# A change to a kernel

A Trainium2 kernel in raw Bass. Each change is traced through the code before it is run; then its result is given, and at the end why.

## The inputs

From the reference program:

~~~python
kernel_name = 'mk_vit_tower_d2_tok_img768_r4_a18938'
~~~

The reference program's inputs, by name, type and shape:

~~~text
x: float32 [64, 96, 96, 3]
L0_tok_gamma: float32 [3840]
L0_tok_beta: float32 [3840]
L0_tok_W: float32 [3840, 192]
L0_tok_b: float32 [192]
L0_attn_W_qkv: float32 [12, 16, 48]
L0_attn_b_qkv: float32 [12, 48]
L0_attn_W_out: float32 [192, 192]
L0_attn_b_out: float32 [192]
L0_ffn_qkv_w: float32 [192, 2304]
L0_ffn_qkv_b: float32 [2304]
L0_ffn_q_norm_w: float32 [64]
L0_ffn_q_norm_b: float32 [64]
L0_ffn_k_norm_w: float32 [64]
L0_ffn_k_norm_b: float32 [64]
L0_ffn_wg_w: float32 [192, 10]
L0_ffn_wg0_w: float32 [192, 2]
L0_ffn_wg1_w: float32 [192, 2]
L0_ffn_proj_w: float32 [768, 192]
L0_ffn_proj_b: float32 [192]
L1_attn_w_qkv: float32 [2304, 192]
L1_attn_w_out: float32 [192, 768]
L1_attn_b_out: float32 [192]
L1_attn_scale: float32 [12]
L1_ffn_w1: float32 [12, 192]
L1_ffn_w2: float32 [3072, 12]
L1_ffn_w_mfc: float32 [3072, 192]
L1_ffn_w_proj: float32 [192, 3072]
~~~

## The kernel

This version passes the check below. Parts that the changes do not touch are left out, as marked.

~~~python
from contextlib import ExitStack
import numpy as np
import concourse.bass as bass
from concourse import mybir
F32 = mybir.dt.float32
F32R = mybir.dt.float32r
BF16 = mybir.dt.bfloat16
U32 = mybir.dt.uint32
ALU = mybir.AluOpType
ACT = mybir.ActivationFunctionType
AX = mybir.AxisListType
IMAGES, SIDE, CHANNELS, PATCH = 64, 96, 3, 16
DIM, HEADS = 192, 12
# ... lines 14 to 16 left out
GT = GROUP_IMAGES * TOKENS
# ... lines 18 to 21 left out
GROUPS = 22
# ... lines 23 to 34 left out
GATES = 14
# ... lines 36 to 39 left out
def build_in(nc, ins, out, ctx):
# ... lines 41 to 65 left out
    v_bias = fixed("v_bias", [GT, 384])
# ... lines 67 to 71 left out
    QC = 2304 + GATES
# ... lines 73 to 80 left out
    bank = [ctx.enter_context(nc.psum_tensor(f"bank{i}", [128, 512], F32)) for i in range(8)]
    loaded = {n: sem("ld_" + n) for n in ("const", "wB", "small", "rawC", "rawD", "tokw", "tokx0", "tokx1",
                                            "ffn", "rawU", "wdn")}
    done = {n: sem("done_" + n) for n in ("A", "B", "C", "D", "E1", "E2")}
# ... lines 85 to 92 left out
    B = Attention("B", shared, weights=wB, qk_bias=qk_bias, v_bias=v_bias, wout=oB, bias=out_bias[0:1, 0, :],
# ... lines 94 to 101 left out
    def _(sp):
# ... lines 103 to 105 left out
        for dst, name in ((wB[:, :, :, :], "wB"), (qk_bias[:, :], "qk_bias"), (v_bias[:, :], "v_bias")):
# ... lines 107 to 113 left out
        phase_end(sp, "B")
# ... lines 115 to 121 left out
    def _(pe):
# ... lines 123 to 128 left out
        B.tensor(pe)
        phase_end(pe, "B")
# ... lines 131 to 140 left out
    def _(act):
# ... lines 142 to 145 left out
        B.scalar(act, beside=prep.scalar)
        phase_end(act, "B")
# ... lines 148 to 157 left out
    def _(dve):
# ... lines 159 to 165 left out
        B.vector(dve, beside=prep.vector)
        phase_end(dve, "B")
# ... lines 168 to 177 left out
    def _(pool):
# ... lines 179 to 181 left out
        phase_end(pool, "B")
# ... lines 183 to 189 left out
def phase_tokenizer(nc, ctx, sem, plan, bank, h, ident, ones, loaded, weights_at):
# ... lines 191 to 207 left out
    s_xn, s_T, s_Tev, s_out, s_h = (sem("A_" + n) for n in ("xn", "T", "Tev", "out", "h"))
# ... lines 209 to 230 left out
    def vector(dve):
# ... lines 232 to 257 left out
        def evacuate(c):
            for j in range(CHUNK_GROUPS):
                n = c * CHUNK_GROUPS + j
                dve.wait_ge(s_out, n + 1)
                dve.tensor_tensor(h[:, n, :], obank[n % 2][0:GT, 0:DIM], bias_bc[:, :], ALU.add).then_inc(s_h, 1)
        for k in range(SHIFTS):
            for t in range(KT):
# ... lines 265 to 267 left out
                else:
                    dve.wait_ge(s_w, (k - 1) * KT + t + 1)
                    dve.scalar_tensor_tensor(out=wtok[:, t, :], in0=w5[:, k, t, :], scalar=scale,
                                             in1=wtok[:, t, :], op0=ALU.mult, op1=ALU.add).then_inc(s_w, 1)
# ... lines 272 to 282 left out
    def scalar(act):
        for c in range(CHUNKS):
# ... lines 285 to 296 left out
            act.activation(sums[:, 4, :], sums[:, 3, :], ACT.Exp, scale=-0.5).then_inc(s_rstd, 1)
            for w in range(PER_SIDE):
                for q in range(3):
# ... lines 300 to 303 left out
                    act.copy(xT[:, 3 * q:3 * q + 3, :, w],
                             tbank[n % 4][0:GT, 0:3 * GT].rearrange("p (t n) -> p t n", t=3)).then_inc(s_Tev, 1)
    def gpsimd(pool):
        for c in range(CHUNKS):
            pool.wait_ge(s_rstd, c + 1)
            for w in range(PER_SIDE):
# ... lines 310 to 312 left out
                pool.tensor_scalar(as_window(xn[n % 3]), window(xraw[c % 2], w), sums[:, 1, w:w + 1],
                                   sums[:, 4, w:w + 1], ALU.add, ALU.mult).then_inc(s_xn, 1)
    def tensor(pe):
# ... lines 316 to 325 left out
        for c in range(CHUNKS):
            for w in range(PER_SIDE):
                m = c * PER_SIDE + w
                pe.wait_ge(s_xn, m + 1)
                for q in range(3):
# ... lines 331 to 333 left out
                    for t in range(3):
                        mm = pe.transpose(tbank[n % 4][0:GT, t * GT:(t + 1) * GT],
                                          xn[m % 3][:, (3 * q + t) * GT:(3 * q + t + 1) * GT], ident[0:GT, 0:GT])
                    mm.then_inc(s_T, 1)
            pe.wait_ge(s_Tev, 3 * PER_SIDE * (c + 1))
            for j in range(CHUNK_GROUPS):
# ... lines 340 to 343 left out
                for t in range(KT):
                    mm = pe.matmul(obank[n % 2][0:GT, 0:DIM],
                                   xT[:, t, rows * j:rows * (j + 1), :].rearrange("p a b -> p (a b)"),
                                   wtok[:, t, :], start=(t == 0), stop=(t == KT - 1))
                mm.then_inc(s_out, 1)
    p.load, p.vector, p.scalar, p.gpsimd, p.tensor = load, vector, scalar, gpsimd, tensor
    return p
def weight_prep(nc, sem, plan, loaded, splitC, splitD):
# ... lines 352 to 360 left out
    s_mean, s_centred, s_hi, s_lo, s_zero = (sem("W_" + n) for n in ("mean", "centred", "hi", "lo", "zero"))
# ... lines 362 to 374 left out
    def vector(dve, g):
# ... lines 376 to 378 left out
        t, lo, hi = centred[n]
        v = t[lo:hi, 0:1536].rearrange("p (a d) -> p a d", d=64)
        if g % 2 == 0:
            dve.wait_ge(loaded["rawC"], 80)
            dve.tensor_reduce(mean[lo:hi, n, :], v, AX.X, ALU.add).then_inc(s_mean, 1)
        else:
            dve.wait_ge(s_mean, n + 1)
            m = mean[lo:hi, n, :].unsqueeze(2).to_broadcast([hi - lo, 24, 64])
            dve.scalar_tensor_tensor(out=v, in0=m, scalar=-1.0 / 64, in1=v, op0=ALU.mult, op1=ALU.add)\
               .then_inc(s_centred, 1)
    def scalar(act, g):
        if g == 5:
            act.wait_ge(s_centred, 1)
            act.copy(splitC[0][:, :], raw0[:, :]).then_inc(s_hi, 1)
        if g == 7:
            act.wait_ge(s_centred, 2)
            act.copy(splitC[2][:, :], raw1[:, :]).then_inc(s_hi, 1)
        if g == 8:
            act.wait_ge(s_centred, 3)
            act.wait_ge(s_zero2, 1)
            act.copy(splitC[3][64:65, :], rawb[64:65, :]).then_inc(s_hi, 1)
        if g == 9:
            act.copy(splitC[3][96:97, :], rawb[96:97, :]).then_inc(s_hi, 1)
        if g == 15:
            act.wait_ge(loaded["rawD"], 48)
            act.copy(splitD[0][:, :], raw0[:, 0:QD]).then_inc(s_hi, 1)
        if g == 16:
            act.copy(splitD[2][:, :], raw1[:, 0:QD]).then_inc(s_hi, 1)
# ... lines 407 to 429 left out
def nth(g, per, k):
    return g * per + k + 1
def after(eng, s, count):
    if count > 0:
        eng.wait_ge(s, count)
def attention_buffers(plan, limit):
    class Buf:
        pass
    b = Buf()
    two = range(2)
    b.stats = [plan(f"t_stats{s}", [GT, 6]) for s in two]
    b.mv = [plan(f"t_mv{s}", [GT, 2]) for s in two]
    b.logv = [plan(f"t_logv{s}", [GT, 1]) for s in two]
    b.rstd = [plan(f"t_rstd{s}", [GT, 1]) for s in two]
    b.xf = [plan(f"t_xf{s}", [GT, 256]) for s in two]
    b.xb = [plan(f"t_xb{s}", [LO, 3, GT]) for s in two]
    b.xt = [plan(f"t_xt{s}", [128, 2, GT]) for s in two]
    b.xh = [plan(f"t_xh{s}", [128, 2, GT], F32R) for s in two]
# ... lines 448 to 460 stand in the diff
    b.rsum = plan("t_rsum", [GT, HEADS])
    b.rinv = plan("t_rinv", [GT, HEADS])
    b.gate = [plan(f"t_gate{s}", [GT, HEADS]) for s in two]
    b.g = [plan(f"t_g{s}", [GT, 16]) for s in two]
    b.g10 = [plan(f"t_g10{s}", [GT, 16]) for s in two]
    b.top = [plan(f"t_top{s}", [GT, 8]) for s in two]
    b.pick = [plan(f"t_pick{s}", [GT, 8]) for s in two]
    b.gone = [plan(f"t_gone{s}", [GT, 16]) for s in two]
    b.gs = [plan(f"t_gs{s}", [GT, 16]) for s in two]
    assert plan.at <= limit, (plan.at, limit)
    return b
class Attention:
    gate_ops = 19
    def __init__(self, kind, buf, weights, wout, bias, nc, sem, bank, h, ident, ones, owner, other,
                 qk_affine=None, head_scale=None, qk_bias=None, v_bias=None):
        self.kind, self.b, self.w, self.wout, self.bias = kind, buf, weights, wout, bias
        self.h, self.ident, self.ones, self.owner, self.other = h, ident, ones, owner, other
        self.qk_affine, self.head_scale, self.qk_bias, self.v_bias = qk_affine, head_scale, qk_bias, v_bias
        self.qbank, self.sbank, self.tbank = bank[0:2], bank[2:4], bank[4:6]
        self.pv = bank[6:8]
        small = kind == "B"
        self.rows = 32 if small else 64
        self.per_tile = 128 // self.rows
# ... lines 484 to 492 stand in the diff
        self.pv_split = [3] if small else [4, 2]
        names = ("stats mv log rstd xf T Tev xh xl Q Qev sq ss norm qn S max exp rinv rg pn PV PVev "
                 "O h gate_d gate_a init").split()
        absent = {"B": "xh xl sq ss norm qn rg gate_d gate_a", "C": "", "D": "rg gate_d gate_a"}[kind].split()
        self.s = {n: sem(f"{kind}_{n}") for n in names if n not in absent}
        self.xf_ops = 1 if small else 2
        self.inits = {"B": 1, "C": 11, "D": 1}[kind]
    def turned(self, what, g, n=0):
        return self.turns.index((what, g, n)) + 1 if g >= 0 else 0
    def turn_bank(self, what, g, n=0):
        return self.tbank[self.turns.index((what, g, n)) % 2]
    def head(self, m):
        c, n = divmod(m, 3)
        return c + 4 * n if self.per_tile == 4 else c % 2 + 2 * (n + 3 * (c // 2))
    def slot(self, hd):
        return [self.head(m) for m in range(HEADS)].index(hd)
    def head_rows(self, hd):
        lo = self.rows * (hd % self.per_tile)
        return lo, lo + self.rows
    def vector(self, dve, beside=None):
        s, b, kind = self.s, self.b, self.kind
# ... lines 514 to 518 left out
        def norm_apply(g):
# ... lines 520 to 522 left out
            after(dve, s["Tev"], self.turned("x", g - 2))
            dve.tensor_scalar(b.xf[k][:, 0:DIM], x, b.mv[k][:, 0:1], b.rstd[k][:, 0:1],
                              ALU.subtract, ALU.mult).then_inc(s["xf"], 1)
            if kind != "B":
                dve.tensor_scalar(b.xf[k][:, DIM:256], x[:, 128:DIM], b.mv[k][:, 0:1], b.rstd[k][:, 0:1],
                                  ALU.subtract, ALU.mult).then_inc(s["xf"], 1)
        def split_hi(g):
            k = g % 2
            after(dve, s["Tev"], self.turned("x", g))
            after(dve, s["Q"], nth(g - 2, self.q_per, self.q_per - 1))
            dve.tensor_copy(b.xh[k][:, :, :], b.xt[k][:, :, :]).then_inc(s["xh"], 1)
            dve.tensor_copy(b.xe[k][0:LO, :], b.xt[k][0:LO, 1, :]).then_inc(s["xh"], 1)
        def squares_sum(g, m):
# ... lines 536 to 538 left out
            if kind == "C":
                dve.tensor_reduce(b.ss[k][:, 12 * m:12 * m + 12], v.rearrange("p (a d) -> p a d", d=64),
                                  AX.X, ALU.add).then_inc(s["ss"], 1)
            else:
                dve.tensor_reduce(b.ss[k][:, 64 * m:64 * m + 64], v.rearrange("p (a d) -> p d a", d=64),
                                  AX.X, ALU.add).then_inc(s["ss"], 1)
# ... lines 545 to 547 left out
        def normalise(g, m):
            k = g % 2
            v = b.raw[k][:, 768 * m:768 * m + 768].rearrange("p (a d) -> p a d", d=64)
            if kind == "C":
                after(dve, s["norm"], nth(g, 4, 2 * m + 1))
                r = b.rn[k][:, 12 * m:12 * m + 12].unsqueeze(2).to_broadcast([GT, 12, 64])
            else:
                after(dve, s["norm"], nth(g, 8, 4 * m + 3))
                r = b.rn[k][:, 64 * m:64 * m + 64].unsqueeze(1).to_broadcast([GT, 12, 64])
            dve.tensor_tensor(v, v, r, ALU.mult).then_inc(s["qn"], 1)
        def row_max(g, c):
            after(dve, s["S"], nth(g, 4, c))
            dve.tensor_reduce(b.nmax[:, 3 * c:3 * c + 3],
                              self.sbank[c % 2][0:GT, 0:3 * GT].rearrange("p (a n) -> p a n", n=GT),
                              AX.X, ALU.max, negate=True).then_inc(s["max"], 1)
        def weigh(g, c):
            k = g % 2
            sl = slice(3 * c, 3 * c + 3)
            first = self.head(3 * c)
            heads = slice(first, first + 2 * self.per_tile + 1, self.per_tile)
            after(dve, s["exp"], nth(g, 12, 3 * c + 2))
            dve.reciprocal(b.rinv[:, sl], b.rsum[:, sl]).then_inc(s["rinv"], 1)
            after(dve, s["rinv"], nth(g, 4, c))
            if kind == "C":
                if c == 0:
                    after(dve, s["gate_d"], nth(g, self.gate_ops, self.gate_ops - 1))
# ... lines 574 to 580 stand in the diff
            x = self.h[:, g, :]
# ... lines 582 to 595 stand in the diff
                n[0] += 1
                if needed:
                    after(dve, s["gate_d"], nth(g, self.gate_ops, n[0] - 1))
            after(dve, s["Qev"], nth(g, self.q_per, 5))
            step(dve.tensor_reduce(gs[:, 0:1], logits[:, 0:10], AX.X, ALU.max), False)
            step(dve.tensor_reduce(gs[:, 1:3], pair(logits[:, 10:14]), AX.X, ALU.max))
            step(dve.tensor_scalar(gv[:, 0:10], logits[:, 0:10], gs[:, 0:1], None, ALU.subtract), False)
            step(dve.tensor_tensor(pair(gv[:, 10:14]), pair(logits[:, 10:14]),
                                   gs[:, 1:3].unsqueeze(2).to_broadcast([GT, 2, 2]), ALU.subtract))
            after(dve, s["gate_a"], nth(g, 1, 0))
            step(dve.tensor_reduce(gs[:, 0:1], gv[:, 0:10], AX.X, ALU.add), False)
            step(dve.tensor_reduce(gs[:, 1:3], pair(gv[:, 10:14]), AX.X, ALU.add))
            step(dve.reciprocal(gs[:, 3:6], gs[:, 0:3]))
            step(dve.tensor_scalar(g10[:, 0:10], gv[:, 0:10], gs[:, 3:4], None, ALU.mult), False)
            step(dve.tensor_tensor(pair(gv[:, 10:14]), pair(gv[:, 10:14]),
                                   gs[:, 4:6].unsqueeze(2).to_broadcast([GT, 2, 2]), ALU.mult))
            step(dve.max(b.top[k][:, :], g10[:, :]))
# ... lines 613 to 617 left out
            step(dve.tensor_reduce(gs[:, 6:7], gv[:, 0:10], AX.X, ALU.add))
# ... lines 619 to 623 left out
            assert n[0] == self.gate_ops
        if kind == "B":
# ... lines 626 to 645 left out
        norm_apply(1)
        if kind == "B":
            values_in(0)
        else:
            for n in range(2):
                split_hi(n)
            for m in range(2):
                squares_sum(0, m)
                normalise(0, m)
            if kind == "C":
                gates(0)
        for g in range(GROUPS):
            more, more2 = g + 1 < GROUPS, g + 2 < GROUPS
            row_max(g, 0)
            if more2:
                norm_apply(g + 2)
            row_max(g, 1)
# ... lines 663 to 687 stand in the diff
                beside(dve, g)
        residual(GROUPS - 1)
    def gpsimd(self, pool):
        s, b = self.s, self.b
        def squares(g, m):
            k = g % 2
            after(pool, s["Qev"], nth(g, self.q_per, 2 * m + 1))
            if self.kind == "C":
                after(pool, s["ss"], nth(g - 1, 2, m))
            else:
                after(pool, s["ss"], nth(g - 1, 4, 2 * m))
            if g == 0 or m == 1:
                after(pool, s["xl"], nth(min(g + 1, GROUPS - 1), 2, 1))
            v = b.raw[k][:, 768 * m:768 * m + 768]
            pool.tensor_tensor(b.sq[:, 768 * m:768 * m + 768], v, v, ALU.mult).then_inc(s["sq"], 1)
        def split_lo(g):
            k = g % 2
# ... lines 705 to 718 left out
        for g in range(GROUPS):
            if g + 1 < GROUPS:
                squares(g + 1, 0)
            if g + 2 < GROUPS:
                split_lo(g + 2)
            if g + 1 < GROUPS:
                squares(g + 1, 1)
    def scalar(self, act, beside=None):
        s, b, kind = self.s, self.b, self.kind
        def norm_root(g):
# ... lines 729 to 732 left out
            act.activation(b.rstd[k][:, :], b.logv[k][:, :], ACT.Exp, scale=-0.5).then_inc(s["rstd"], 1)
        def copy_x(g):
            k = g % 2
            after(act, s["T"], self.turned("x", g))
            t = self.turn_bank("x", g)
            if kind == "B":
                act.copy(b.xb[k][:, :, :], t[0:LO, 0:3 * GT].rearrange("p (a n) -> p a n", a=3)).then_inc(s["Tev"], 1)
            else:
                after(act, s["xl"], nth(g - 2, 2, 1))
                after(act, s["xh"], nth(g - 2, 2, 1))
                act.copy(b.xt[k][:, :, :], t[:, 0:2 * GT].rearrange("p (a n) -> p a n", a=2)).then_inc(s["Tev"], 1)
        def copy_chunk(g, c):
            k = g % 2
            after(act, s["Q"], nth(g, self.q_per, c))
            src = self.qbank[c % 2]
            if c < 4:
                if c == 0:
                    after(act, s["T"], self.turned("qk", g - 2, self.qk_uses - 1))
# ... lines 751 to 761 stand in the diff
                after(act, s["ss"], nth(g, 2, m))
                sl = slice(12 * m, 12 * m + 12)
                act.activation(b.lg[k][:, sl], b.ss[k][:, sl], ACT.Ln, bias=1e-5, scale=1.0 / 64).then_inc(s["norm"], 1)
                after(act, s["norm"], nth(g, 4, 2 * m))
                act.activation(b.rn[k][:, sl], b.lg[k][:, sl], ACT.Exp, scale=-0.5).then_inc(s["norm"], 1)
            else:
                after(act, s["ss"], nth(g, 4, 2 * m + 1))
                sl = slice(64 * m, 64 * m + 64)
                act.activation(b.lg[k][:, sl], b.ss[k][:, sl], ACT.Ln).then_inc(s["norm"], 1)
                after(act, s["norm"], nth(g, 8, 4 * m))
                act.activation(b.rn[k][:, sl], b.lg[k][:, sl], ACT.Exp, scale=0.5).then_inc(s["norm"], 1)
                after(act, s["norm"], nth(g, 8, 4 * m + 1))
                act.activation(b.lg[k][:, sl], b.rn[k][:, sl], ACT.Ln, bias=1e-8).then_inc(s["norm"], 1)
                after(act, s["norm"], nth(g, 8, 4 * m + 2))
                act.activation(b.rn[k][:, sl], b.lg[k][:, sl], ACT.Exp, scale=-0.5).then_inc(s["norm"], 1)
        def copy_qk(g, u):
            after(act, s["T"], self.turned("qk", g, u))
            if u == 0:
                after(act, s["S"], nth(g - 1, 4, 3))
            src = self.turn_bank("qk", g, u)[:, 0:3 * GT].rearrange("p (a n) -> p a n", a=3)
            dst = b.qkT[:, 3 * u:3 * u + 3, :]
            is_q = u < self.qk_uses // 2
            if kind == "B":
                for t in range(3):
                    ins = act.activation(dst[:, t, :], src[:, t, :], ACT.Identity,
                                         scale=float(DIM) ** -0.5 if is_q else 1.0,
                                         bias=self.qk_bias[:, 3 * u + t:3 * u + t + 1])
            elif kind == "C":
                n = 0 if is_q else 2
                ins = act.activation(dst, src, ACT.Identity, scale=self.qk_affine[:, n:n + 1],
                                     bias=self.qk_affine[:, n + 1:n + 2])
            elif is_q:
                for t in range(3):
                    ins = act.activation(dst[:, t, :], src[:, t, :], ACT.Copy,
                                         scale=self.head_scale[:, 6 + 3 * u + t:6 + 3 * u + t + 1])
            else:
                ins = act.copy(dst, src)
            ins.then_inc(s["Tev"], 1)
# ... lines 800 to 809 stand in the diff
            if c == 0:
                after(act, s["PV"], nth(g - 1, len(self.pv_split), len(self.pv_split) - 1))
            src = self.turn_bank("p", g, c)[0:GT, 0:4 * GT]
            act.copy(b.pT[:, 4 * c:4 * c + 4, :], src.rearrange("p (a n) -> p a n", a=4)).then_inc(s["Tev"], 1)
        def copy_o(g, n):
            w, t0 = self.pv_split[n], 4 * n
            after(act, s["PV"], nth(g, len(self.pv_split), n))
            if n == 0:
                after(act, s["O"], nth(g - 1, 1, 0))
            act.copy(b.oT[:, t0:t0 + w, :], self.pv[n][:, 0:w * GT].rearrange("p (a n) -> p a n", a=w))\
               .then_inc(s["PVev"], 1)
        def gate_exp(g):
            k = g % 2
            after(act, s["gate_d"], nth(g, self.gate_ops, 3))
            act.activation(b.g[k][:, 0:GATES], b.g[k][:, 0:GATES], ACT.Exp).then_inc(s["gate_a"], 1)
        act.wait_ge(s["init"], self.inits)
        for n in range(3):
            norm_root(n)
        for n in range(2):
            copy_x(n)
        if kind != "B":
            for c in range(6):
# ... lines 832 to 870 stand in the diff
                gate_exp(g + 1)
            if beside:
                beside(act, g)
    def tensor(self, pe):
        s, b, kind = self.s, self.b, self.kind
        I = self.ident
        def turn_x(g):
            k = g % 2
            t = self.turn_bank("x", g)
            after(pe, s["xf"], nth(g, self.xf_ops, self.xf_ops - 1))
            after(pe, s["Tev"], self.turned("x", g) - 2)
            w = 64 if kind == "B" else 128
            for n in range(3 if kind == "B" else 2):
                mm = pe.transpose(t[0:w, n * GT:(n + 1) * GT], b.xf[k][:, w * n:w * (n + 1)], I[0:GT, 0:GT])
            mm.then_inc(s["T"], 1)
        def project(g, c):
            k = g % 2
            dst = self.qbank[(self.q_per * g + c) % 2]
            after(pe, s["Qev"], nth(g, self.q_per, c) - 2)
            if kind == "B":
                after(pe, s["Tev"], self.turned("x", g))
                for t in range(3):
                    mm = pe.matmul(dst[0:GT, 128 * t:128 * t + 128], b.xb[k][:, t, :], self.w[:, t, 2, :],
                                   start=True, stop=True)
                mm.then_inc(s["Q"], 1)
                return
            if c == 0:
                after(pe, s["xh"], nth(g, 2, 1))
                after(pe, s["xl"], nth(g, 2, 1))
            n = 384 + (GATES if kind == "C" and c == 5 else 0)
            cols = slice(384 * c, 384 * c + n)
            o = dst[0:GT, 0:n]
            hi, lo, hi2, lo2 = self.w
            last = 97 if kind == "C" else LO
            pe.matmul(o, b.xh[k][:, 0, :], hi[:, cols], start=True, stop=False)
            pe.matmul(o, b.xh[k][:, 0, :], lo[:, cols], start=False, stop=False)
            pe.matmul(o, b.xl[k][:, :], hi[:, cols], start=False, stop=False)
            pe.matmul(o, b.xh[k][:, 1, :], hi2[:, cols], start=False, stop=False)
            pe.matmul(o, b.xe[k][0:last, :], lo2[:, cols], start=False, stop=True).then_inc(s["Q"], 1)
        def turn_qk(g, u):
            k = g % 2
            bank = self.turn_bank("qk", g, u)
            after(pe, s["Tev"], self.turned("qk", g, u) - 2)
            if kind == "B":
                after(pe, s["Tev"], self.turned("x", g))
            else:
                after(pe, s["qn"], nth(g, 2, u // 2))
            for n in range(3):
                o = bank[:, n * GT:(n + 1) * GT]
                if kind == "B":
                    mm = pe.matmul(o, self.w[:, n, u, :], b.xb[k][:, n, :], start=True, stop=True)
                else:
                    mm = pe.transpose(o, b.raw[k][:, 128 * (3 * u + n):128 * (3 * u + n + 1)], I[0:GT, 0:GT])
            mm.then_inc(s["T"], 1)
        def scores(g, c):
            o = self.sbank[c % 2]
            after(pe, s["exp"], nth(g, 12, 3 * c - 1) - 3)
            after(pe, s["Tev"], self.turned("qk", g, self.qk_uses - 1))
            lo, hi = self.head_rows(self.head(3 * c))
            pe.matmul(o[0:GT, 0:3 * GT], self.owner[lo:lo + GROUP_IMAGES, :], self.other[lo:lo + GROUP_IMAGES, :],
                      start=True, stop=True, skip_group_check=True)
            for n in range(3):
                t = self.head(3 * c + n) // self.per_tile
                mm = pe.matmul(o[0:GT, n * GT:(n + 1) * GT], b.qkT[lo:hi, t, :], b.qkT[lo:hi, self.tiles + t, :],
                               start=False, stop=True, skip_group_check=True)
            mm.then_inc(s["S"], 1)
        def turn_p(g, c):
            t = self.turn_bank("p", g, c)
# ... lines 939 to 945 stand in the diff
            per = len(self.pv_split)
            after(pe, s["PVev"], nth(g - 1, per, n))
            after(pe, s["Tev"], self.turned("p", g, 2))
            after(pe, s["Qev"], nth(g, self.q_per, self.q_per - 1))
            for t in range(self.pv_split[n]):
# ... lines 951 to 957 stand in the diff
            after(pe, s["PVev"], nth(g, len(self.pv_split), len(self.pv_split) - 1))
            after(pe, s["h"], nth(g - 1, 1, 0))
            o = self.pv[1][0:GT, 256:256 + DIM]
            for t in range(self.tiles):
                pe.matmul(o, b.oT[:, t, :], self.wout[:, t, :], start=(t == 0), stop=False)
            pe.matmul(o, self.ones[0:1, 0:GT], self.bias, start=False, stop=True).then_inc(s["O"], 1)
        for n in range(2):
            turn_x(n)
        after(pe, s["init"], self.inits)
        for c in range(self.q_per):
# ... lines 968 to 1006 stand in the diff
    BITS = 30
    UNIT = 4
    UNITS = [UNIT] * (GROUPS // UNIT) + ([GROUPS % UNIT] if GROUPS % UNIT else [])
    def __init__(self, nc, sem, plan, bank, h, ident, ones, loaded, top):
        self.h, self.ident, self.bank, self.loaded = h, ident, bank, loaded
        two = range(2)
        self.stats = [plan(f"f_stats{s}", [GT, 6]) for s in two]
        self.mv = [plan(f"f_mv{s}", [GT, 2]) for s in two]
        self.logv = [plan(f"f_logv{s}", [GT, 1]) for s in two]
        self.rstd = [plan(f"f_rstd{s}", [GT, 1]) for s in two]
        self.xf = [plan(f"f_xf{s}", [GT, 256]) for s in two]
        self.xt = [plan(f"f_xt{s}", [128, 2, GT]) for s in two]
        self.xh = plan("f_xh", [128, 2, self.NT], F32R)
        self.xl = plan("f_xl", [128, self.NT], F32R)
        self.pooled = plan("f_pooled", [128, 2, self.NI])
        self.wu = [plan(f"f_wu{n}", [128 if n < 3 else LO, HID], F32R) for n in range(4)]
# ... lines 1023 to 1029 left out
        self.raw = [plan(f"f_raw{n}", [128, HID]) for n in two]
# ... lines 1031 to 1037 left out
        names = ("stats mv log rstd xf T Tev xh xl pool c1 c1s ck max nmax exp rsum rinv p init cand count step "
# ... lines 1039 to 1050 left out
    def vector_norm(self, dve):
# ... lines 1052 to 1057 left out
        def apply(g):
            k = g % 2
            dve.wait_ge(s["rstd"], g + 1)
            if g >= 2:
                dve.wait_ge(s["T"], g - 1)
# ... lines 1063 to 1066 left out
        def split(g):
# ... lines 1068 to 1070 left out
            dve.tensor_reduce(self.pooled[:, :, 3 * g:3 * g + 3],
                              self.xt[k][:, :, :].rearrange("p a (m n) -> p a m n", n=TOKENS), AX.X, ALU.add)\
# ... lines 1073 to 1076 left out
        for g in range(GROUPS):
            if g + 2 < GROUPS:
                stats(g + 2)
            if g + 1 < GROUPS:
                apply(g + 1)
            split(g)
    def scalar_norm(self, act):
        s = self.s
        for g in range(GROUPS + 1):
            if g < GROUPS:
# ... lines 1087 to 1090 left out
                act.activation(self.rstd[k][:, :], self.logv[k][:, :], ACT.Exp, scale=-0.5).then_inc(s["rstd"], 1)
            if g:
                m = g - 1
                act.wait_ge(s["T"], m + 1)
# ... lines 1095 to 1097 left out
                act.copy(self.xt[m % 2][:, :, :], self.bank[m % 2][:, 0:2 * GT].rearrange("p (a n) -> p a n", a=2))\
                   .then_inc(s["Tev"], 1)
        act.wait_ge(self.loaded["rawU"], 48)
        act.copy(self.wu[0][:, :], self.raw[0][:, :]).then_inc(s["whi"], 1)
        act.copy(self.wu[2][:, :], self.raw[1][:, :]).then_inc(s["whi"], 1)
    def gpsimd_norm(self, pool):
        s = self.s
        for g in range(GROUPS):
# ... lines 1106 to 1114 left out
        pool.wait_ge(s["xl"], 2 * GROUPS)
# ... lines 1116 to 1122 left out
    def tensor_norm(self, pe):
        s = self.s
        for g in range(GROUPS):
# ... lines 1126 to 1129 left out
            for a in range(2):
                mm = pe.transpose(self.bank[k][:, a * GT:(a + 1) * GT], self.xf[k][:, 128 * a:128 * (a + 1)],
                                  self.ident[0:GT, 0:GT])
            mm.then_inc(s["T"], 1)
    def tensor_select(self, pe):
# ... lines 1135 to 1143 left out
        for q in range(4):
            pe.wait_ge(s["mask"], 1)
            for n in range(6):
                t = 6 * q + n
                mm = pe.transpose(self.bank[q][:, n * NI:(n + 1) * NI], self.scan[:, 128 * t:128 * (t + 1)],
                                  self.ident[0:NI, 0:NI])
            mm.then_inc(s["mT"], 1)
    def scalar_select(self, act):
# ... lines 1152 to 1155 left out
        for c in range(HID // 512):
            act.activation(self.p[:, 512 * c:512 * c + 512], self.bank[c][0:NI, :], ACT.Exp, bias=sm[:, 6:7],
                           accum_out=sm[:, 8 + c:9 + c]).then_inc(s["exp"], 1)
        for q in range(4):
            act.wait_ge(s["mT"], q + 1)
            act.copy(self.maskT[:, 6 * q:6 * q + 6, :],
                     self.bank[q][:, 0:6 * NI].rearrange("p (a n) -> p a n", a=6)).then_inc(s["mTev"], 1)
    def vector_select(self, dve):
# ... lines 1164 to 1174 left out
        dve.tensor_reduce(sm[:, 14:15], sm[:, 8:14], AX.X, ALU.add).then_inc(s["rsum"], 1)
        dve.wait_ge(s["rsum"], 1)
        dve.reciprocal(sm[:, 15:16], sm[:, 14:15]).then_inc(s["rinv"], 1)
        dve.wait_ge(s["rinv"], 1)
# ... lines 1179 to 1181 left out
        for n in range(self.BITS):
            dve.tensor_tensor(cand, prefix, one_bit, ALU.bitwise_or).then_inc(s["cand"], 1)
            dve.wait_ge(s["cand"], n + 1)
            dve.tensor_scalar(self.eq[:, :], self.p[:, :], cand.bitcast(F32), None, ALU.is_ge, ALU.add,
# ... lines 1186 to 1194 left out
        dve.tensor_scalar(self.eq[:, :], self.p[:, :], threshold, None, ALU.is_gt, ALU.add,
                          accum_out=sm[:, 17:18]).then_inc(s["eq"], 1)
        dve.wait_ge(s["eq"], 1)
        dve.tensor_scalar(sm[:, 18:19], sm[:, 17:18], -1.0, float(TOPK), ALU.mult, ALU.add).then_inc(s["eq"], 1)
# ... lines 1199 to 1201 left out
        dve.tensor_tensor_scan(self.scan[:, :], self.eq[:, :], self.eq[:, :], 0.0, ALU.add, ALU.max)\
# ... lines 1203 to 1207 left out
        dve.scalar_tensor_tensor(out=self.scan[:, :], in0=self.p[:, :], scalar=threshold, in1=self.scan[:, :],
                                 op0=ALU.is_gt, op1=ALU.add).then_inc(s["mask"], 1)
# ... lines 1210 to 1215 left out
    def tensor_mlp(self, pe):
# ... lines 1217 to 1220 left out
        def up(m):
# ... lines 1222 to 1226 left out
            hi, lo, hi2, lo2 = self.wu
            pe.matmul(o, hi[:, f], self.xh[:, 0, cols], start=True, stop=False)
            pe.matmul(o, lo[:, f], self.xh[:, 0, cols], start=False, stop=False)
            pe.matmul(o, hi[:, f], self.xl[:, cols], start=False, stop=False)
            pe.matmul(o, hi2[:, f], self.xh[:, 1, cols], start=False, stop=False)
            pe.matmul(o, lo2[:, f], self.xh[0:LO, 1, cols], start=False, stop=True).then_inc(s["up"], 1)
        def down(m):
# ... lines 1234 to 1237 left out
            for j in range(n):
                o = self.bank[4 + 2 * (u % 2) + j // 2][0:GT, 256 * (j % 2):256 * (j % 2) + DIM]
                mm = pe.matmul(o, self.hid[m % 4][:, j * GT:(j + 1) * GT], self.wd[:, t, :],
                               start=(t == 0 and j % 2 == 0), stop=(t == HT - 1), skip_group_check=True)
            mm.then_inc(s["dn"], 1)
# ... lines 1243 to 1248 left out
    def vector_mlp(self, dve):
# ... lines 1250 to 1252 left out
        def finish(u, g0, n):
            dve.wait_ge(s["dn"], HT * (u + 1))
            for j in range(n):
                o = self.bank[4 + 2 * (u % 2) + j // 2][0:GT, 256 * (j % 2):256 * (j % 2) + DIM]
                dve.tensor_tensor(self.h[:, g0 + j, :], o, self.h[:, g0 + j, :], ALU.add).then_inc(s["h"], 1)
        late = None
        for m, (u, g0, n, t) in enumerate(order):
# ... lines 1260 to 1263 left out
            dve.scalar_tensor_tensor(
                out=self.hid[m % 4][:, 0:n * GT].rearrange("p (a n) -> p a n", n=TOKENS),
                in0=self.bank[m % 4][:, 0:n * GT].rearrange("p (a n) -> p a n", n=TOKENS), scalar=0.0,
                in1=self.maskT[:, t, i0:i0 + ni].unsqueeze(2).to_broadcast([128, ni, TOKENS]),
# ... lines 1268 to 1275 left out
    def store(self, sp, out, stored):
        flat = out.rearrange("b n d -> (b n) d")
        total = IMAGES * TOKENS
        for g in range(GROUPS):
# ... lines 1280 to 1282 left out
        sp.wait_ge(stored, 16 * GROUPS)
def Plan_at(plan, at):
    return type(plan)(at)
def layouts(x, L0_tok_gamma, L0_tok_beta, L0_tok_W, L0_tok_b, L0_attn_W_qkv, L0_attn_b_qkv, L0_attn_W_out,
# ... lines 1287 to 1291 left out
    A = {}
# ... lines 1293 to 1312 left out
    A["count"] = np.broadcast_to(np.repeat(n, CHANNELS, 1).reshape(1, WSIZE), (GT, WSIZE)).copy()
    w = np.zeros((4, 16, 3, 3, 4, 32), f)
    src = np.asarray(L0_attn_W_qkv).reshape(3, 4, 16, 3, 16)
    bias = np.zeros((3, 3, 4, 32), f)
    bias[..., :16] = np.asarray(L0_attn_b_qkv).reshape(3, 4, 3, 16).transpose(2, 0, 1, 3)
    for j in range(4):
        w[j, :, :, :, j, :16] = src[:, j].transpose(1, 0, 2, 3)
    A["wB"] = w.reshape(LO, 3, 3, 128)
    A["qk_bias"] = np.ascontiguousarray(bias[:2].reshape(6, 128).T)
    A["v_bias"] = np.tile(bias[2].reshape(1, 384), (GT, 1))
    o = np.zeros((HEADS, 32, DIM), f)
    o[:, :16] = np.asarray(L0_attn_W_out).reshape(HEADS, 16, DIM)
    A["oB"] = np.ascontiguousarray(o.reshape(3, 128, DIM).transpose(1, 0, 2))
    wc = np.zeros((DIM + 1, 2304 + GATES), f)
# ... lines 1327 to 1335 left out
    A["wD"] = np.ascontiguousarray(np.asarray(L1_attn_w_qkv).T)
    A["oD"] = np.ascontiguousarray(np.asarray(L1_attn_w_out).T.reshape(6, 128, DIM).transpose(1, 0, 2))
    sc = np.repeat(np.asarray(L1_attn_scale).reshape(6, 2), 64, 1).T
    A["head_scale"] = np.ascontiguousarray(np.concatenate([sc, np.ones((128, 6), f)], 1))
    A["out_bias"] = np.stack([np.asarray(L0_attn_b_out), np.asarray(L0_ffn_proj_b), np.asarray(L1_attn_b_out)])[None]
    A["w1"] = np.ascontiguousarray(np.asarray(L1_ffn_w1).T)
    A["w2"] = np.ascontiguousarray(np.asarray(L1_ffn_w2).T)
    A["w_mfc"] = np.ascontiguousarray(np.asarray(L1_ffn_w_mfc).T)
    A["w_proj"] = np.ascontiguousarray(np.asarray(L1_ffn_w_proj).T.reshape(HT, 128, DIM).transpose(1, 0, 2))
# ... lines 1345 to 1361 left out
~~~

## The check

Each version is built for the chip and then run in the instruction-level simulator with its race detector on. The run must end, and the outputs must be finite and agree with the reference within bounds. A version can fail by a data race, a semaphore race, a deadlock, NaN or inf, wrong values, a read of memory that it has not written, or a refusal by the build. The simulator fills memory that was never written with NaN and refuses most reads of bytes that still belong to an earlier tile.

## Change 1, to the kernel above

~~~diff
--- before.py
+++ after.py
@@ -448,13 +448,13 @@
     b.xl = [plan(f"t_xl{s}", [128, GT], F32R) for s in two]
     b.xe = [plan(f"t_xe{s}", [97, GT], F32R) for s in two]
     b.raw = [plan(f"t_raw{s}", [GT, 1536]) for s in two]
-    b.v = [plan(f"t_v{s}", [GT, 768 + GATES]) for s in two]
+    b.v = [plan(f"t_v{s}", [GT, 768 + GATES]) for s in range(3)]
     b.sq = plan("t_sq", [GT, 1536])
     b.ss = [plan(f"t_ss{s}", [GT, 128]) for s in two]
     b.lg = [plan(f"t_lg{s}", [GT, 128]) for s in two]
     b.rn = [plan(f"t_rn{s}", [GT, 128]) for s in two]
     b.qkT = plan("t_qkT", [128, 12, GT])
-    b.p = plan("t_p", [GT, HEADS, GT])
+    b.p = [plan(f"t_p{s}", [GT, HEADS, GT]) for s in two]
     b.pT = plan("t_pT", [GT, HEADS, GT])
     b.oT = plan("t_oT", [128, 6, GT])
     b.nmax = plan("t_nmax", [GT, HEADS])
@@ -484,9 +484,9 @@
         self.tiles = HEADS // self.per_tile
         self.qk_uses = 2 if small else 4
         self.turns = [("x", 0, 0), ("x", 1, 0)] + [("qk", 0, u) for u in range(self.qk_uses)]
-        for g in range(GROUPS):
+        for g in range(GROUPS + 1):
+            self.turns += [("p", g - 1, c) for c in range(3)] if g else []
             self.turns += [("x", g + 2, 0)] if g + 2 < GROUPS else []
-            self.turns += [("p", g, c) for c in range(3)]
             self.turns += [("qk", g + 1, u) for u in range(self.qk_uses)] if g + 1 < GROUPS else []
         self.vd = 32 if small else 64
         self.q_per = 1 if small else 6
@@ -574,7 +574,8 @@
                 dve.tensor_tensor(b.rinv[:, sl], b.rinv[:, sl], b.gate[k][:, heads], ALU.mult)\
                    .then_inc(s["rg"], 1)
                 after(dve, s["rg"], nth(g, 4, c))
-            dve.tensor_tensor(b.p[:, sl, :], b.p[:, sl, :], b.rinv[:, sl].unsqueeze(2).to_broadcast([GT, 3, GT]),
+            p = b.p[k][:, sl, :]
+            dve.tensor_tensor(p, p, b.rinv[:, sl].unsqueeze(2).to_broadcast([GT, 3, GT]),
                               ALU.mult).then_inc(s["pn"], 1)
         def residual(g):
             after(dve, s["O"], nth(g, 1, 0))
@@ -582,14 +583,14 @@
             dve.tensor_tensor(x, self.pv[1][0:GT, 256:256 + DIM], x, ALU.add).then_inc(s["h"], 1)
         def values_in(g):
             after(dve, s["Q"], nth(g, 1, 0))
-            after(dve, s["PV"], nth(g - 2, 1, 0))
-            dve.tensor_tensor(b.v[g % 2][:, 0:384], self.qbank[g % 2][0:GT, 0:384], self.v_bias[:, :], ALU.add)\
+            after(dve, s["PV"], nth(g - 3, 1, 0))
+            dve.tensor_tensor(b.v[g % 3][:, 0:384], self.qbank[g % 2][0:GT, 0:384], self.v_bias[:, :], ALU.add)\
                .then_inc(s["Qev"], 1)
         def gates(g):
             k = g % 2
             n = [0]
             gv, gs, g10 = b.g[k], b.gs[k], b.g10[k]
-            logits = b.v[k][:, 768:768 + GATES]
+            logits = b.v[g % 3][:, 768:768 + GATES]
             pair = lambda t: t.rearrange("p (a c) -> p a c", c=2)
             def step(instruction, needed=True):
                 instruction.then_inc(s["gate_d"], 1)
@@ -663,25 +664,25 @@
             if kind != "B" and more:
                 squares_sum(g + 1, 0)
             weigh(g, 0)
-            if g:
-                residual(g - 1)
-            if kind != "B" and more2:
-                split_hi(g + 2)
             row_max(g, 2)
             if kind != "B" and more:
                 normalise(g + 1, 0)
+            if kind != "B" and more2:
+                split_hi(g + 2)
             weigh(g, 1)
             if kind != "B" and more:
                 squares_sum(g + 1, 1)
-            row_max(g, 3)
             if kind == "B" and more:
                 values_in(g + 1)
+            row_max(g, 3)
             weigh(g, 2)
-            weigh(g, 3)
             if kind != "B" and more:
                 normalise(g + 1, 1)
+            weigh(g, 3)
             if g + 3 < GROUPS:
                 norm_stats(g + 3)
+            if g:
+                residual(g - 1)
             if kind == "C" and more:
                 gates(g + 1)
             if beside:
@@ -751,11 +752,11 @@
                 act.copy(b.raw[k][:, 384 * c:384 * c + 384], src[0:GT, 0:384]).then_inc(s["Qev"], 1)
             else:
                 if c == 4:
-                    after(act, s["PV"], nth(g - 2, 2, 1))
+                    after(act, s["PV"], nth(g - 3, 2, 1))
                     if kind == "C":
-                        after(act, s["gate_d"], nth(g - 2, self.gate_ops, self.gate_ops - 1))
+                        after(act, s["gate_d"], nth(g - 3, self.gate_ops, self.gate_ops - 1))
                 w = 384 + (GATES if kind == "C" and c == 5 else 0)
-                act.copy(b.v[k][:, 384 * (c - 4):384 * (c - 4) + w], src[0:GT, 0:w]).then_inc(s["Qev"], 1)
+                act.copy(b.v[g % 3][:, 384 * (c - 4):384 * (c - 4) + w], src[0:GT, 0:w]).then_inc(s["Qev"], 1)
         def roots(g, m):
             k = g % 2
             if kind == "C":
@@ -800,10 +801,10 @@
         def exps(g, c):
             after(act, s["max"], nth(g, 4, c))
             if c == 0:
-                after(act, s["T"], self.turned("p", g - 1, 2))
+                after(act, s["T"], self.turned("p", g - 2, 2))
             for n in range(3):
                 m = 3 * c + n
-                act.activation(b.p[:, m, :], self.sbank[c % 2][0:GT, n * GT:(n + 1) * GT], ACT.Exp,
+                act.activation(b.p[g % 2][:, m, :], self.sbank[c % 2][0:GT, n * GT:(n + 1) * GT], ACT.Exp,
                                bias=b.nmax[:, m:m + 1], accum_out=b.rsum[:, m:m + 1]).then_inc(s["exp"], 1)
         def copy_p(g, c):
             after(act, s["T"], self.turned("p", g, c))
@@ -832,39 +833,48 @@
                 copy_chunk(0, c)
                 if c in (3, 5):
                     roots(0, (c - 3) // 2)
-        for u in range(self.qk_uses):
-            copy_qk(0, u)
         if kind == "C":
             gate_exp(0)
-        for g in range(GROUPS):
+        for g in range(GROUPS + 1):
+            this, before = g < GROUPS, g > 0
             chunks = kind != "B" and g + 1 < GROUPS
+            if this:
+                for u in range(self.qk_uses):
+                    copy_qk(g, u)
             if chunks:
                 copy_chunk(g + 1, 0)
+            if before:
+                copy_p(g - 1, 0)
+            if chunks:
                 copy_chunk(g + 1, 1)
-            exps(g, 0)
+            if this:
+                exps(g, 0)
+            if before:
+                copy_p(g - 1, 1)
+            if this:
+                exps(g, 1)
+            if before:
+                copy_p(g - 1, 2)
+            if chunks:
+                copy_chunk(g + 1, 2)
+                copy_chunk(g + 1, 3)
             if g + 2 < GROUPS:
                 copy_x(g + 2)
+            if this:
+                exps(g, 2)
             if chunks:
-                copy_chunk(g + 1, 2)
-            exps(g, 1)
+                roots(g + 1, 0)
+            if before:
+                copy_o(g - 1, 0)
             if chunks:
-                copy_chunk(g + 1, 3)
-                roots(g + 1, 0)
                 copy_chunk(g + 1, 4)
-            exps(g, 2)
+            if this:
+                exps(g, 3)
+            if before and len(self.pv_split) > 1:
+                copy_o(g - 1, 1)
             if chunks:
                 copy_chunk(g + 1, 5)
-            copy_p(g, 0)
-            exps(g, 3)
-            copy_p(g, 1)
-            if chunks:
                 roots(g + 1, 1)
-            copy_p(g, 2)
-            if g + 1 < GROUPS:
-                for u in range(self.qk_uses):
-                    copy_qk(g + 1, u)
-            for n in range(len(self.pv_split)):
-                copy_o(g, n)
             if g + 3 < GROUPS:
                 norm_root(g + 3)
             if kind == "C" and g + 1 < GROUPS:
@@ -939,7 +949,7 @@
             after(pe, s["Tev"], self.turned("p", g, c) - 2)
             after(pe, s["pn"], nth(g, 4, c + 1))
             for n in range(4):
-                mm = pe.transpose(t[0:GT, n * GT:(n + 1) * GT], b.p[:, 4 * c + n, :], I[0:GT, 0:GT])
+                mm = pe.transpose(t[0:GT, n * GT:(n + 1) * GT], b.p[g % 2][:, 4 * c + n, :], I[0:GT, 0:GT])
             mm.then_inc(s["T"], 1)
         def values(g, n):
             k = g % 2
@@ -951,7 +961,7 @@
                 for j in range(self.per_tile):
                     hd = (4 * n + t) * self.per_tile + j
                     lo, hi = self.head_rows(hd)
-                    mm = pe.matmul(self.pv[n][lo:hi, t * GT:(t + 1) * GT], b.v[k][:, self.vd * hd:self.vd * (hd + 1)],
+                    mm = pe.matmul(self.pv[n][lo:hi, t * GT:(t + 1) * GT], b.v[g % 3][:, self.vd * hd:self.vd * (hd + 1)],
                                    b.pT[:, self.slot(hd), :], start=True, stop=True)
             mm.then_inc(s["PV"], 1)
         def output(g):
@@ -968,39 +978,47 @@
             project(0, c)
         for u in range(self.qk_uses):
             turn_qk(0, u)
-        for g in range(GROUPS):
-            more = g + 1 < GROUPS
+        for g in range(GROUPS + 1):
+            this, before, more = g < GROUPS, g > 0, g + 1 < GROUPS
             chunks = kind != "B" and more
             if chunks:
                 project(g + 1, 0)
+            if before:
+                turn_p(g - 1, 0)
+            if chunks:
                 project(g + 1, 1)
-            scores(g, 0)
-            scores(g, 1)
+            if this:
+                scores(g, 0)
+            if before:
+                turn_p(g - 1, 1)
+            if this:
+                scores(g, 1)
+            if before:
+                turn_p(g - 1, 2)
+            if chunks:
+                project(g + 1, 2)
+                project(g + 1, 3)
+            if kind == "B" and more:
+                project(g + 1, 0)
             if g + 2 < GROUPS:
                 turn_x(g + 2)
-            if chunks:
-                project(g + 1, 2)
-            if g:
-                output(g - 1)
-            if chunks:
-                project(g + 1, 3)
-            scores(g, 2)
+            if this:
+                scores(g, 2)
+            if before:
+                values(g - 1, 0)
             if chunks:
                 project(g + 1, 4)
-            scores(g, 3)
+            if this:
+                scores(g, 3)
+            if before and len(self.pv_split) > 1:
+                values(g - 1, 1)
             if chunks:
                 project(g + 1, 5)
-            turn_p(g, 0)
-            if kind == "B" and more:
-                project(g + 1, 0)
-            turn_p(g, 1)
-            turn_p(g, 2)
+            if before:
+                output(g - 1)
             if more:
                 for u in range(self.qk_uses):
                     turn_qk(g + 1, u)
-            for n in range(len(self.pv_split)):
-                values(g, n)
-        output(GROUPS - 1)
 class FeedForward:
     NT = GROUPS * GT
     NI = GROUPS * GROUP_IMAGES
~~~

### Trace

1. Hunks in order.
 - Buffers: `b.v` grows to three slots, `b.p` to two.
 - `self.turns`: the p turns of group g-1 now stand at trip g, before x(g+2) and qk(g+1).
 - `weigh`: writes `b.p[k]`.
 - `values_in`: slot g % 3, waits PV of g-3. `gates` reads `b.v[g % 3]`.
 - Vector loop: `residual(g-1)` moves to the end of the trip; `split_hi`, `values_in`, `normalise` are reordered.
 - `copy_chunk`: v slot g % 3, waits on g-3. `exps`: `b.p[g % 2]`, waits T of p(g-2).
 - Scalar loop: GROUPS+1 trips, copy_p and copy_o one group late, copy_qk at trip start.
 - Tensor: `turn_p` and `values` take the new slots; the loop is skewed by one.

2. Space. One extra v is 782 × 4 = 3128 bytes per partition. One extra p is 12 × GT × 4. `sums[:, 1, w:w + 1]` and the `[GT, …]` tiles bound GT by 128. TOKENS for a 96 side with patch 16 is 36; 64 images in 22 groups gives 3 per group, so GT = 108. Extra p is 5184 bytes, so growth is about 8312 bytes. The limit passed to `attention_buffers` is left out, so the total cannot be formed; `assert plan.at <= limit` stays an open risk.

3. Do the turns match the order on TensorE? For kind C, turns: x0, x1, qk0 u0..3; trip 0: x2, qk1 u0..3; trip 1: p0 c0..2, x3, qk2 u0..3; trip 22: p21 c0..2. Tensor: trip 0 runs turn_x(2), turn_qk(1,·); trip 1 runs turn_p(0,0..2), turn_x(3), turn_qk(2,·). They agree. The bank is index % 2 and each turn waits Tev of two turns before.

4. ScalarE's Tev order: copy_x 0 and 1, then trip 0: copy_qk(0,0..3), copy_x(2); trip 1: copy_qk(1,·), copy_p(0,0..2), copy_x(3); trip 2: copy_qk(2,·). This is x0 x1 qk0 x2 qk1 p0 x3 qk2, equal to the turns. Trip 22: copy_p(21,·) last. The counts therefore mean what they name.

5. `qkT` is single. copy_qk(g,0) waits S of (g-1, 3). Scores (g-1,3) are issued in trip g-1 before turn_qk(g), so there is no cycle. On the other side, scores(g,0) waits Tev of qk(g, last). Closed.

6. Scores and `sbank`: scores(g,c) waits exp `nth(g,12,3c-1) - 3` = 12g+3c-3, all exps of two chunks before. For c=0 that is (g-1, chunks 0..2). row_max also reads that bank, but exps wait max for the chunk, so exp completion implies it. Closed.

7. `b.p[g % 2]`: exps(g,0) waits T of p(g-2,2), which TensorE issues in trip g-1. turn_p(g-1,c) waits pn `nth(g-1,4,c+1)`, that is chunks 0..c+1 of group g-1; transposes 4c..4c+3 need chunk (4c+3)//3 = 1, 2, 3, so it holds. The exps of c>0 follow c=0 on the ScalarE queue.

8. `rsum`, `nmax`, `rinv` stay single.
 - exps(g,c) writes rsum columns 3c..3c+2, which reciprocal(g-1,c) read on VectorE. row_max(g,c) is ordered after weigh(g-1,c) in VectorE's queue, and exps wait max(g,c). Does weigh's reciprocal completion precede? The multiply waits rinv for that chunk before issue, so reciprocal(g-1,c) is complete before row_max(g,c) is issued.
 - nmax: row_max(g,c) overwrites columns read by exps(g-1,c); weigh(g-1,c) waited on exp(g-1,c). Closed.
 - rinv: reciprocal(g,c) overwrites the columns that the p multiply of (g-1,c) reads on the same engine. For c=3 that multiply is weigh(g-1,3), many instructions earlier. The old code had the same pair; reciprocal(g,c) waits for the exps of (g,c), those wait max(g,c), and row_max(g,c) is issued after that multiply.

9. `pT` is single. copy_p(g-1,0) waits PV of (g-2, last), issued by TensorE in trip g-1. Later copies follow. values(g-1,n) waits Tev of p(g-1,2). Closed.

10. v slots for C: copy_chunk(g+1,4) writes slot (g+1) % 3 after PV of (g-2, 1). Readers of that slot are values(g-2,·), issued in trip g-1, and `gates(g-2)`, waited through gate_d. The values(g,n) wait on Qev for (g, last) covers the write. `project(g+1,·)` waits Qev two chunks before. For B, values_in(g+1) waits PV of g-2, likewise trip g-1. Closed.

11. `pv` banks. For C, pv[0] holds 4 × 108 = 432 columns, and pv[1] holds 2 × 108 = 216 columns plus output at 256..447. values(g-1,0) waits PVev of (g-2,0); values(g-1,1) writes pv[1] after PVev (g-2,1). Must it also wait for `residual(g-2)`, which reads pv[1] on VectorE? A PE write with a VectorE read in one bank would be a collision, which the Trainium skill's PSUM page says hardware does not arbitrate. Old order: values(g,1) came in trip g after output(g-1) in the same trip; residual(g-1) ran in trip g after weigh(g,0), and turn_p(g,·) waited pn (g, 1..3), chunks after that residual in VectorE's queue. So the old code was ordered through pn. The new order has to be followed.

12. New order for C: output(g-2) is issued at the end of trip g-1; residual(g-2) runs in VectorE trip g-1, after weigh(g-1,3). In trip g, turn_p(g-1,2) waits pn(g-1,3), incremented by weigh(g-1,3), before residual(g-2). values(g-1,1) follows scores(g,3), which waits exp (g, chunks 0, 1). Those exps wait max(g,0) and max(g,1), issued by row_max(g,·) in VectorE trip g, after residual(g-2). VectorE is strict FIFO, and weigh(g,·) stands between with semaphore waits. So residual(g-2) is complete in time for C and D while `this` is true. The last trip g = 22 has no scores: values(21,1) follows turn_p(21,2) waiting pn(21,3), values(21,0), nothing from scores.

13. Trip 22 in numbers: VectorE trip 21 ends weigh(21,3), residual(20) (waits O for 20), then `residual(21)`. TensorE: output(20) is issued at the end of trip 21; turn_p(21,0..2), values(21,0), values(21,1). values(21,1) waits PVev `nth(20,2,1)`, Tev p(21,2), Qev. None of these follows s["h"] of 20. Only `output` has `after(pe, s["h"], nth(g - 1, 1, 0))`, and it comes after values. So residual(20)'s read of pv[1] columns 256..447 and values(21,1)'s write of columns 0..215 are unordered. The bytes differ but the bank and quadrants are the same.

14. For B: `pv_split` is [3]; values(g,0) writes pv[0] while residual reads pv[1], so there is no shared bank. The trouble is limited to C and D, in the last trip. For C the trip precedes `phase_end`, which does not help within it.

15. Could timing close it in practice? output(20) is 6 matmuls plus a bias matmul, followed in TensorE's queue by turn_p(21,0). residual(20) is issued after weigh(21,3) and the O wait. turn_p(21,2) needs pn(21,3); at that moment residual(20) may start. Then copy_p(21,2), values(21,0) with 8 matmuls, and values(21,1) follow, so residual(20) is likely finished by time alone. A race detector judges order, not timing, if it works on banks.

16. The written data: does values(21,1) with `start=True` disturb output(20)? Start clears bits, not data, so residual(20) still reads proper values. Output(21) waits h of 20. The values themselves survive.

17. Deadlock scan, C trip g. TensorE turn_p(g-1,0) needs pn(g-1,1), from VectorE trip g-1. ScalarE: copy_chunk(g+1,0) needs project(g+1,0), issued first. exps(g,0) needs row_max(g,0), from scores(g,0), after turn_p(g-1,0); turn_p(g-1,1) needs Tev of two turns before, qk(g,3), done at trip start. turn_p(g-1,2) waits copy_p(g-1,0). project(g+1,2) needs Qev of chunk 0. VectorE: `squares_sum(g+1,0)` needs squares on Pool, which needs Qev chunk 1 and `xl` of split_lo(g+1); split_lo(g+2) needs xt from copy_x(g+2). squares(g+1,1) waits xl of g+2. Fine. VectorE split_hi(g+2) waits Tev x(g+2), which ScalarE does before exps(g,2); VectorE's row_max(g,2) and normalise(g+1,0) stand before split_hi. normalise(g+1,0) needs roots(g+1,0), after exps(g,2), after row_max(g,2): ordered. split_hi's Q wait is of trip g-1.
 weigh(g,1) needs exps(g,1): fine. squares_sum(g+1,1) needs chunks 2, 3. row_max(g,3) needs scores(g,3), after project(g+1,4), needing Qev chunk 2. normalise(g+1,1) needs roots(g+1,1), after copy_chunk 5, needing project 5. weigh(g,3) needs exps(g,3). residual(g-1) needs output(g-1), which needs PVev and h(g-2). turn_qk(g+1) needs qn. ScalarE gate_exp(g+1) needs gates after residual. No cycle.
 B: values_in(g+1) precedes row_max(g,3); project(g+1,0) needs xb(g+1), earlier. turn_x(g+2) waits Tev two before, p(g-1,1). Closed. xb reuse in copy_x(g+2) overwrites xb[g % 2], read by turn_qk(g) and project(g), which precede turn_x(g+2) on TensorE and so its T count. Closed.

18. Residual and `h`: norm_stats(g+3) reads other groups; residual writes group g-1, whose norm read ended long before. Closed.

19. Weighing. An unordered pair stands on every schedule: residual(20) reading bank 7 against values(21,1) writing it in the last trip of C and D. It is a matter of one bank with disjoint columns, so it is caught only if the detector checks banks, which the stated PSUM rule supports. The other open point is the left-out space limit. Forecast: a data race by a PSUM bank conflict is the likeliest failure, with a pass possible if the bank pair is not flagged.

Verdict before the run: it fails with a data race (chance of passing: 42 in 100).

### Result

The version failed with a data race.

~~~text
PsumBankConflict: PSUM bank conflict (core 0): PE WRITE(bank7) and the earlier DVE READ(bank7) both use PSUM bank 7, partitions 0-31, and nothing orders them: the earlier instruction is DVE instruction #1529 and engine PE is only synchronized with DVE instructions through #1528.
Prior Instruction I-17851 : DVE TensorTensor wait:S[C_O]>=21 out=[dt.float32@h_49_set+3840:[[4608, 108], [1, 192]]] in=[dt.float32@bank7_set+256:[[512, 108], [1, 192]], dt.float32@h_49_set+3840:[[4608, 108], [1, 192]]] op=AluOpType.add  update:S[C_h]++1
Current Instruction I-5578 :  PE Matmult wait:S[C_Qev]>=132 out=[dt.float32@bank7_set:[[512, 64], [1, 108]]] in=[dt.float32@t_pT_128_set+756:[[1296, 108], [1, 108]], dt.float32@t_v0_115_set+512:[[782, 108], [1, 64]]] start_tensor_calc=True stop_tensor_calc=True tile_size=(128, 64) tile_position=(0, 0) 
~~~

## Trying a fix

Step 13 found it. DVE #1529, waiting for `C_O` >= 21, is `residual(20)`; the PE Matmult, whose nearest wait is `C_Qev` >= 132 = 22 * 6, is `values(21, 1)`, head 8 in slot 7. PE knows DVE only through #1528; the bank 7 writer must wait for `h`.

~~~diff
--- before.py
+++ after.py
@@ -956,4 +956,6 @@
             per = len(self.pv_split)
             after(pe, s["PVev"], nth(g - 1, per, n))
+            if n:
+                after(pe, s["h"], nth(g - 1, 1, 0))
             after(pe, s["Tev"], self.turned("p", g, 2))
             after(pe, s["Qev"], nth(g, self.q_per, self.q_per - 1))
~~~

`values(21, 1)` now waits for `h` >= 21, which `residual(20)` raises after `output(20)`, already ahead of it on TensorE, so no cycle arises. `copy_o(21, 1)` follows through `PV`, which also orders its bank 7 read. B has only n = 0 and is unchanged. No buffer grows. The remaining risk is a second fault in kind D, in the feed-forward phase or in left-out lines that this stop in C hid. Chance of passing: 85 in 100.

The patched version passed the check.

The pass confirms that the `h` wait orders the bank 7 pair in C, and that no second fault showed in D or later; the patched version was not run on a chip. The patch cures the fault. It gives up only the last trip's freedom between `residual(20)` and `values(21, 1)`; earlier trips had that order already. The same wait directly before `values(g - 1, 1)` in the tensor loop would do too. The skewed loop and the extra slots stay.

## Why change 1 failed

In earlier trips `scores(g, 3)` carried order through exp and max past the residual. Trip 22 issues no scores. In the passing kernel `residual(g - 1)` stood before `weigh(g, 1)`, so the pn waits of `turn_p` covered it.

The deciding rule is in the message and the Trainium skill's PSUM page: two engines in one bank and quadrant collide even on disjoint columns. If they overlap in time, a chip raises an error and the read may return wrong data. Whether they would overlap on a chip was not measured.

The trace in hindsight. Step 13 decided it: its finding that no wait before `values(21,1)` follows residual(20) holds.

Step 16's "still reads proper values" is not safe for a chip if the two accesses overlap: the PSUM page says colliding readers mostly get wrong data.

Step 12 is false in "weigh(g,·) stands between with semaphore waits": `row_max(g, 0)` and `row_max(g, 1)`, whose max counts those exps wait for, both come before `weigh(g, 0)`. Its conclusion for the earlier trips stands on VectorE's queue order alone.

Step 2 rested on a left-out limit; the run got past the build, which settles that. Step 19's doubt whether banks are checked is settled: they are. Step 15's timing guess stays open. The failing run did not reach kind D's same pair; the patched version orders it by the same line and passed.

To carry over. When a software-pipelined loop gains a drain trip and a reader of a shared PSUM bank moves later, check the last trip on its own, besides the steady trips, for the wait that orders that reader before the next write to its bank.
